# A change to a kernel

A Trainium2 kernel in raw Bass. Each change is traced through the code before it is run; then its result is given, and at the end why.

## The inputs

From the reference program:

~~~python
kernel_name = 'mk_decoder_preln_d4_seqx_r8_3357f6'
~~~

The reference program's inputs, by name, type and shape:

~~~text
x: float32 [8, 128, 128]
ctx_1024: float32 [8, 128, 128]
mask_BxSxS2_bf0: bool [8, 128, 128]
L0_attn_Wq: float32 [128, 1024]
L0_attn_Wkv: float32 [128, 64]
L0_attn_null_kv: float32 [64]
L0_attn_Wout: float32 [1024, 128]
L0_xattn_Wk: float32 [128, 128]
L0_xattn_bk: float32 [128]
L0_xattn_Wq: float32 [128, 128]
L0_xattn_bq: float32 [128]
L0_xattn_Wv: float32 [128, 128]
L0_xattn_bv: float32 [128]
L0_xattn_W1: float32 [128, 512]
L0_xattn_b1: float32 [512]
L0_xattn_W2: float32 [512, 128]
L0_xattn_b2: float32 [128]
L0_ffn_w_gate: float32 [512, 128]
L0_ffn_w_up: float32 [512, 128]
L0_ffn_w_down: float32 [128, 512]
L1_attn_in_proj_w: float32 [644, 128]
L1_attn_conv_w: float32 [384, 4]
L1_attn_conv_b: float32 [384]
L1_attn_init_states: float32 [4, 64, 64]
L1_attn_dt_bias: float32 [4]
L1_attn_A_log: float32 [4]
L1_attn_D: float32 [4]
L1_attn_norm_w: float32 [256]
L1_attn_out_proj_w: float32 [128, 256]
L1_xattn_wq_w: float32 [128, 128]
L1_xattn_wq_b: float32 [128]
L1_xattn_wk_w: float32 [128, 128]
L1_xattn_wk_b: float32 [128]
L1_xattn_wv_w: float32 [128, 128]
L1_xattn_wv_b: float32 [128]
L1_xattn_wo_w: float32 [128, 128]
L1_xattn_wo_b: float32 [128]
L1_ffn_router_scale: float32 [128]
L1_ffn_router_w: float32 [128, 8]
L1_ffn_gating_w: float32 [8, 2, 256, 128]
L1_ffn_linear_w: float32 [8, 256, 128]
L1_ffn_per_expert_scale: float32 [8]
L2_attn_Wq: float32 [128, 768]
L2_attn_Wk: float32 [128, 768]
L2_attn_Wv: float32 [128, 1536]
L2_attn_Wg: float32 [128, 1536]
L2_attn_Wo: float32 [1536, 128]
L2_attn_conv_q: float32 [768, 4]
L2_attn_conv_k: float32 [768, 4]
L2_attn_conv_v: float32 [1536, 4]
L2_attn_Wgk: float32 [128, 12]
L2_attn_Wb: float32 [128, 12]
L2_attn_b_b: float32 [12]
L2_attn_A_log: float32 [12]
L2_attn_dt_bias: float32 [12]
L2_attn_g_norm_weight: float32 [128]
L2_xattn_w_q: float32 [128, 128]
L2_xattn_b_q: float32 [128]
L2_xattn_w_k: float32 [128, 128]
L2_xattn_b_k: float32 [128]
L2_xattn_w_v: float32 [128, 128]
L2_xattn_b_v: float32 [128]
L2_xattn_w_o: float32 [128, 128]
L2_xattn_b_o: float32 [128]
L2_ffn_router_w: float32 [64, 128]
L2_ffn_correction_bias: float32 [64]
L2_ffn_up_w: float32 [64, 128, 64]
L2_ffn_down_w: float32 [64, 64, 128]
L2_ffn_shared_up_w: float32 [128, 256]
L2_ffn_shared_down_w: float32 [256, 128]
L3_attn_w_r: float32 [128, 128]
L3_attn_w_k: float32 [128, 128]
L3_attn_w_v: float32 [128, 128]
L3_attn_w_g: float32 [128, 128]
L3_attn_w_o: float32 [128, 128]
L3_attn_time_maa_k: float32 [128]
L3_attn_time_maa_v: float32 [128]
L3_attn_time_maa_r: float32 [128]
L3_attn_time_maa_g: float32 [128]
L3_attn_time_decay: float32 [16]
L3_attn_time_faaaa: float32 [16]
L3_attn_ln_g: float32 [128]
L3_attn_ln_b: float32 [128]
L3_xattn_Wq: float32 [128, 128]
L3_xattn_Wk: float32 [128, 128]
L3_xattn_Wv: float32 [128, 128]
L3_xattn_Wo: float32 [128, 128]
L3_ffn_W1: float32 [8, 128, 512]
L3_ffn_b1: float32 [8, 512]
L3_ffn_W2: float32 [8, 512, 128]
L3_ffn_b2: float32 [8, 128]
L3_ffn_Wr: float32 [128, 8]
L3_ffn_br: float32 [8]
~~~

## The kernel

This version passes the check below. Parts that the changes do not touch are left out, as marked.

~~~python
import numpy as np
import concourse.bass as bass
from concourse import mybir
F32 = mybir.dt.float32
BF16 = mybir.dt.bfloat16
U8 = mybir.dt.uint8
ALU = mybir.AluOpType
ACT = mybir.ActivationFunctionType
X = mybir.AxisListType.X
B, T, D = 8, 128, 128
H, HD = 16, 8
TOK = B * T
HALF = 512
# ... lines 14 to 31 left out
def has_unit(i, r, back, per, units=None):
    units = B // 2 * per if units is None else units
    return not isinstance(i, int) or 0 <= per * i + r - back < units
class Stage:
# ... lines 36 to 43 left out
    def sb(self, name, shape, dtype=F32):
        return self.nc.alloc_sbuf_tensor(f"{self.name}_{name}", shape, dtype)
    def sem(self, name):
        return self.nc.alloc_semaphore(f"{self.name}_{name}")
class Pack:
    def __init__(self, tile, places, loaded):
        self.tile, self.places, self.loaded = tile, places, loaded
    def __getitem__(self, name):
        at, rows, cols = self.places[name]
        return self.tile[0:rows, at:at + cols]
class Net:
    pass
def bc(ap, axis, n):
    a = ap.unsqueeze(axis)
    shape = list(a.shape)
    shape[axis] = n
    return a.to_broadcast(shape)
def rows_of(ap, n):
    return ap.rearrange("p (a b) -> p a b", a=n)
def layer_norm(nc, g, st, loads, awaited):
    norm = Norm(nc, g, st, name="first_")
# ... lines 65 to 91 left out
def turn_context(nc, g, loads):
    with Stage(nc, "context") as st:
        ctx = st.sb("ctx", [T, B, D])
        loaded, turned = st.sem("loaded"), st.sem("turned")
        with nc.Block() as block:
# ... lines 97 to 105 left out
            def _(pe):
                pe.wait_ge(g.const.loaded, 16)
                pe.wait_ge(loaded, 16)
                for half in range(2):
                    for j in range(4):
                        last = nc.tensor.transpose(g.bank[half][:, j * T:(j + 1) * T], ctx[:, 4 * half + j, :], g.ident)
                    last.then_inc(turned, 1)
            @block.scalar
            def _(act):
                for half in range(2):
                    act.wait_ge(turned, half + 1)
                    nc.scalar.activation(g.ctxT[:, half * HALF:(half + 1) * HALF], g.bank[half][:], ACT.Copy)
            @block.vector
            def _(dve):
                dve.wait_ge(g.const.loaded, 16)
                dve.wait_ge(g.x_loaded, 16)
                nc.vector.tensor_copy(g.ident_bf[:], g.ident)
# ... lines 123 to 135 stand in the diff
        name = "ahead_" if ahead else name
        (self.var_ready, self.rstd_ready, self.h_ready, self.turned, self.hT_kept) = (
            st.sem(name + s) for s in ("var_ready", "rstd_ready", "h_ready", "turned", "hT_kept"))
        self.stats, self.moments, self.var, self.rstd, self.power = g.norm_scratch
        self.rooted, self.scaled, self.kept = 0, 0, 0
        if not ahead:
            self.scaled, self.kept = g.norm_scaled, g.norm_kept
            self.rooted = max(g.norm_rooted, self.scaled)
            g.norm_rooted, g.norm_scaled, g.norm_kept = 0, 0, 0
    def take_moments(self, dve, half, eps=1e-5):
# ... lines 146 to 154 left out
        b = slice(4 * half, 4 * half + 4)
        nc.vector.tensor_scalar(self.var[:, b], self.moments[:, b, 1], eps, None, ALU.add).then_inc(self.var_ready, 1)
    def invert(self, pool, half):
        if half < self.rooted:
            return
        b = slice(4 * half, 4 * half + 4)
        pool.wait_ge(self.var_ready, half + 1 - self.rooted)
        self.nc.gpsimd.tensor_tensor(self.rstd[:, b], self.var[:, b], self.power[:, b], ALU.pow).then_inc(self.rstd_ready, 1)
    def scale(self, dve, half):
        nc, g = self.nc, self.g
        if half < self.scaled:
# ... lines 166 to 168 left out
        for n in range(4 * half, 4 * half + 4):
            nc.vector.tensor_scalar(g.h[:, n, :], g.x[:, n, :], self.moments[:, n, 0:1], self.rstd[:, n:n + 1],
                                    ALU.subtract, ALU.mult).then_inc(self.h_ready, 1)
    def turn(self, pe, half, bank):
        if half < self.kept:
            return
        for j in range(4):
            if half >= self.scaled:
                pe.wait_ge(self.h_ready, 4 * (half - self.scaled) + j + 1)
            last = self.nc.tensor.transpose(bank[:, j * T:(j + 1) * T], self.g.h[:, 4 * half + j, :], self.g.ident)
        last.then_inc(self.turned, 1)
    def await_turned(self, engine, half):
        if half >= self.kept:
            engine.wait_ge(self.turned, half + 1 - self.kept)
    def keep(self, act, half, bank):
# ... lines 184 to 186 left out
        self.nc.scalar.activation(self.g.hT[:, half * HALF:(half + 1) * HALF], bank[:], ACT.Copy).then_inc(self.hT_kept, 1)
# ... lines 188 to 190 left out
def multi_query_attention(nc, g, w, st):
    NH, DH, Q = 16, 64, 4
# ... lines 193 to 195 left out
    norm, ahead = Norm(nc, g, st), Norm(nc, g, st, ahead=True)
    qT, kvT, kv = st.sb("qT", [128, NH // 2, TOK]), st.sb("kvT", [128, B, W]), st.sb("kv", [T, B, DH])
    causal, null_wide = st.sb("causal", [T, W], BF16), st.sb("null_wide", [128, T])
    top, shift, sums, inv = (st.sb(s, [T, 4, Q]) for s in ("top", "shift", "sums", "inv"))
    p, pT, oT = st.sb("p", [T, 4, Q, W]), st.sb("pT", [T, 3, Q * T]), st.sb("oT", [128, 4, 2 * T])
    (made, kept_act, kept_dve, null_ready, null_done, scored, shifted, exped, inverted, normed, turned, pT_kept_act,
     pT_kept_dve, mixed, oT_kept, projected, added) = (
        st.sem(s) for s in ("made", "kept_act", "kept_dve", "null_ready", "null_done", "scored", "shifted", "exped",
                            "inverted", "normed", "turned", "pT_kept_act", "pT_kept_dve", "mixed", "oT_kept",
# ... lines 205 to 222 left out
    def queries(i):
        j, half = (Q0.index(i), 0) if i in Q0 else (Q1.index(i), 1)
        return qT[:, j, half * HALF:(half + 1) * HALF]
# ... lines 226 to 230 left out
    with nc.Block() as block:
# ... lines 232 to 252 left out
        def _(pe):
            def make(i, lhsT, half):
                if i >= 4:
                    await_kept(pe, i - 4)
                nc.tensor.matmul(part(i)[:], lhsT, g.hT[:, half * HALF:(half + 1) * HALF], start=True, stop=True).then_inc(made, 1)
# ... lines 258 to 267 left out
            def scores(s):
# ... lines 269 to 279 left out
                if s >= 3:
                    pe.wait_ge(exped, s - 2)
# ... lines 282 to 290 left out
                last.then_inc(scored, 1)
            def turn(m):
# ... lines 293 to 297 left out
                last.then_inc(turned, 1)
            def mix(m):
# ... lines 300 to 307 left out
                last.then_inc(mixed, 1)
# ... lines 309 to 344 left out
            for s in range(2, UNITS + 6):
# ... lines 346 to 353 left out
                if s == 32:
                    pe.wait_ge(exped, 30)
                    ahead.turn(pe, 0, bank[4])
        @block.scalar
        def _(act):
            def keep_hT(half):
                act.wait_ge(norm.turned, half + 1)
                nc.scalar.activation(g.hT[:, half * HALF:(half + 1) * HALF], part(3 * half)[:], ACT.Copy).then_inc(kept_act, 1)
            def keep_queries(i):
                act.wait_ge(made, MADE.index(i) + 1)
                nc.scalar.activation(queries(i), part(i)[:], ACT.Copy).then_inc(kept_act, 1)
            def weigh(s):
                act.wait_ge(shifted, s + 1)
                if s >= 4:
                    act.wait_ge(turned, s - 3)
# ... lines 369 to 375 left out
                last.then_inc(exped, 1)
            def keep_turned(m):
                act.wait_ge(turned, m + 1)
                if m >= 3:
                    act.wait_ge(mixed, m - 2)
                nc.scalar.activation(pT[:, m % 3, :], tps[:], ACT.Copy).then_inc(pT_kept_act, 1)
# ... lines 382 to 401 left out
        def _(dve):
            def keep_keys(i, half):
                dve.wait_ge(made, MADE.index(i) + 1)
                nc.vector.tensor_copy(keys(half), rows_of(part(i)[:], 4)).then_inc(kept_dve, 1)
# ... lines 406 to 408 left out
            def keep_values(i, half):
                dve.wait_ge(made, MADE.index(i) + 1)
                nc.vector.tensor_tensor(kv[:, 4 * half:4 * half + 4, :], rows_of(part(i)[:, 0:4 * DH], 4),
                                        bc(w["null_row"][:, 0:DH], 1, 4), ALU.subtract).then_inc(kept_dve, 1)
            def find_shift(s):
                dve.wait_ge(scored, s + 1)
                nc.vector.tensor_reduce(top[:, s % 4, :].rearrange("p (a j) -> p a j", a=2), both_banks(s), X, ALU.max)
                dve.drain()
                nc.vector.tensor_scalar(shift[:, s % 4, :], top[:, s % 4, :], -SCALE, None, ALU.mult).then_inc(shifted, 1)
            def invert(m):
                dve.wait_ge(exped, m + 1)
                nc.vector.reciprocal(inv[:, m % 4, :], sums[:, m % 4, :]).then_inc(inverted, 1)
            def keep_turned(m):
                dve.wait_ge(turned, m + 1)
                if m >= 3:
                    dve.wait_ge(mixed, m - 2)
                nc.vector.tensor_copy(pT[:, m % 3, :], tps[:]).then_inc(pT_kept_dve, 1)
            def keep_mixed(m):
                dve.wait_ge(mixed, m + 1)
# ... lines 428 to 456 left out
            for s in range(2, UNITS + 6):
# ... lines 458 to 470 left out
                if s == 29:
                    dve.wait_ge(norm.turned, 2)
                    ahead.scale(dve, 0)
    g.norm_scaled, g.norm_kept = 1, 1
def small_head_attention(nc, g, w, st, scale, keys_from, mask=None, mask_source=None, out_weight=None):
    LAST = B + 3
    G = 4
    carries = out_weight is not None
# ... lines 479 to 497 stand in the diff
    mix, o_bank, top_bank = bank[0], bank[1][:, 0:T], bank[3][:, 0:T]
    turned_bank, out_bank = bank[4], bank[5][:, 0:D]
    hT_bank, q_bank, k_bank, v_bank = (bank[0], bank[4]), (bank[2], bank[5]), (bank[1], bank[6]), (bank[3], bank[7])
    keys_here = keys_from is g.hT
    last_bias = "bo" in w.places and out_weight is not None
    def half_of(t, half):
        return t[:, half * HALF:(half + 1) * HALF]
    with nc.Block() as block:
        @block.sync
        def _(sp):
            start_loads(sp, st.loads, [])
        @block.gpsimd
        def _(pool):
            if mask_source is not None:
                pool.wait_ge(g.mask_loaded, 16)
                nc.gpsimd.tensor_scalar(mask_source[0][:], mask_source[1][:], NEG, None, ALU.mult).then_inc(mask_ready, 1)
            pool.wait_ge(w.loaded, 16)
# ... lines 515 to 522 stand in the diff
            norm.invert(pool, 1)
            for b in range(4, B):
# ... lines 525 to 536 stand in the diff
        def _(pe):
            def make_keys(half):
                nc.tensor.matmul(k_bank[half][:], w["wk"], half_of(keys_from, half), start=True, stop=True).then_inc(k_made, 1)
            def make_values(half):
                nc.tensor.matmul(v_bank[half][:], g.ident, bc(w["bv"], 1, 4), start=True, stop=False, skip_group_check=True)
                for j in range(4):
# ... lines 543 to 545 left out
                last.then_inc(v_made, 1)
            def make_queries(half):
                norm.await_kept(pe, half)
                nc.tensor.matmul(q_bank[half][:], w["wq"], half_of(g.hT, half), start=True, stop=True).then_inc(q_made, 1)
            def scores(n):
                if n == 0:
# ... lines 552 to 562 stand in the diff
                    pe.wait_ge(oT_kept, n - 3)
                if mask is not None:
                    if n == 0 and mask_source is not None:
                        pe.wait_ge(mask_ready, 1)
                    for i in range(G):
                        nc.tensor.matmul(score[i][:], g.ident_bf[:], bc(mask(n), 1, 4), start=True, stop=False)
                for i in range(G):
                    rows = slice(32 * i, 32 * i + 32)
# ... lines 571 to 580 stand in the diff
                    pe.wait_ge(normed, n - 1)
                if n >= 3 and out_weight is not None:
                    pe.wait_ge(added, n - 2)
                if mask is not None:
                    for i in range(G):
                        nc.tensor.matmul(flip[i][:], mask(n), bc(g.ident_bf[:], 1, 4), start=True, stop=False,
                                         skip_group_check=True)
                for r in range(4):
                    for i in range(G):
                        rows = slice(32 * i, 32 * i + 32)
# ... lines 591 to 600 stand in the diff
            def mix_values(n):
                pe.wait_ge(exped, G * (n + 1))
                if n + 2 < B:
                    pe.wait_ge(topped, G * (n + 2) + 1)
                for R in range(2):
                    for s in range(2):
                        for j in range(4):
                            h = 8 * R + 2 * j + s
                            last = nc.tensor.matmul(mix[32 * j:32 * j + 32, R * T:(R + 1) * T], values[:, n, h, :],
                                                    pT[:, n % 2, h, :], start=(s == 0), stop=(s == 1))
                last.then_inc(mixed, 1)
            def turn_out(n):
                pe.wait_ge(normed, n + 1)
                if n + 3 < B:
                    pe.wait_ge(topped, G * (n + 3) + 2)
# ... lines 616 to 622 stand in the diff
                    pe.wait_ge(exped, G * (n + 2) + 2)
                nc.tensor.matmul(out_bank, oT[:, n * T:(n + 1) * T], out_weight, start=True, stop=True).then_inc(projected, 1)
            def turn_mixed(n):
                pe.wait_ge(raw_kept, n + 1)
                if n + 1 < B:
                    pe.wait_ge(exped, G * (n + 1) + 1)
                for R in range(2):
                    last = nc.tensor.transpose(turned_bank[:, R * T:(R + 1) * T], raw[:, R, :], g.ident)
                last.then_inc(turned, 1)
# ... lines 632 to 636 left out
            if norm.scaled and not norm.kept:
                norm.turn(pe, 0, hT_bank[0])
            make_values(0)
            if not norm.scaled:
# ... lines 641 to 651 left out
            for k in range(1, LAST):
# ... lines 653 to 666 left out
                if carries and k == B:
                    ahead.turn(pe, 0, score[2])
        @block.scalar
        def _(act):
            def keep_keys():
                act.wait_ge(shift_ready, 1)
                act.wait_ge(k_made, 1)
                for r in range(4):
                    nc.scalar.activation(ks[:, r, 0:HALF], k_bank[0][:], ACT.Identity, bias=shift[:, r:r + 1],
                                         scale=g.in_group[:, r:r + 1]).then_inc(k_kept, 1)
            def keep_queries(half):
                act.wait_ge(q_made, half + 1)
                nc.scalar.activation(half_of(qT, half), q_bank[half][:], ACT.Identity, bias=w["bq"]).then_inc(q_kept, 1)
            def keep_values(half):
                act.wait_ge(cleared, half + 1)
                act.wait_ge(v_made, half + 1)
                nc.scalar.activation(slots[:, 32 * half:32 * half + 32], v_bank[half][:].rearrange("p (m s d) -> p m s d", s=2, d=HD),
                                     ACT.Copy).then_inc(v_kept, 1)
            def weigh(n, banks):
                if n >= 2:
                    act.wait_ge(mixed, n - 1)
                for i in banks:
# ... lines 689 to 694 stand in the diff
            def keep_raw(n):
                act.wait_ge(mixed, n + 1)
                nc.scalar.activation(raw[:], rows_of(mix[:, 0:2 * T], 2), ACT.Copy).then_inc(raw_kept, 1)
            if norm.kept:
                keep_queries(0)
            if not keys_here:
# ... lines 701 to 703 left out
                keep_queries(0)
            if keys_here:
                keep_keys()
            keep_values(0)
            norm.keep(act, 1, hT_bank[1])
            keep_queries(1)
# ... lines 710 to 715 stand in the diff
                if 0 <= k - 3 < B:
# ... lines 717 to 722 stand in the diff
                    ahead.keep(act, 0, score[2])
        @block.vector
        def _(dve):
            def find_top(n):
                if n >= 1:
# ... lines 728 to 738 stand in the diff
                nc.vector.reciprocal(inv[:], heads[:, :, 2 * HD:2 * HD + 2])
                dve.drain()
# ... lines 741 to 755 stand in the diff
                    keep_top(k)
                if 0 <= k - 3 < B and out_weight is not None:
                    add(k - 3)
                if 0 <= k - 2 < B:
                    normalise(k - 2)
                if carries and k == 7:
# ... lines 762 to 768 left out
    return oT, ks
def cross_attention(nc, g, w, st):
    small_head_attention(nc, g, w, st, HD ** -0.5, g.ctxT, out_weight=w["wo"])
def masked_cross_attention(nc, g, w, st):
    mask = st.sb("mask", [T, B, T], BF16)
    small_head_attention(nc, g, w, st, HD ** -0.5, g.ctxT, lambda n: mask[:, n, :], (mask, g.mask8), out_weight=w["wo"])
def attention_with_mlp(nc, g, w, st):
# ... lines 776 to 778 left out
    up, kept, down = st.sem("up"), st.sem("kept"), st.sem("down")
    ahead = Norm(nc, g, st, ahead=True)
    ternary = TernaryWeights(nc, g, st)
    with nc.Block() as block:
# ... lines 783 to 786 left out
        def _(pe):
            for m in range(2 * NJ):
# ... lines 789 to 793 left out
                nc.tensor.matmul(bank[m % 6][:], w["w1"][:, j * 128:(j + 1) * 128],
                                 oT[:, half * HALF:(half + 1) * HALF], start=True, stop=True).then_inc(up, 1)
# ... lines 796 to 807 left out
        def _(act):
            for m in range(2 * NJ):
                j, half = m % NJ, m // NJ
                act.wait_ge(up, m + 1)
                nc.scalar.activation(hid[:, j, half * HALF:(half + 1) * HALF], bank[m % 6][:], ACT.Gelu,
                                     bias=w["b1"][:, j:j + 1]).then_inc(kept, 1)
        @block.vector
        def _(dve):
            def add(half):
                b = slice(4 * half, 4 * half + 4)
                dve.wait_ge(down, half + 1)
                nc.vector.tensor_tensor(g.x[:, b, :], g.x[:, b, :], rows_of(bank[6 + half][:], 4), ALU.add)
# ... lines 820 to 828 left out
class TernaryWeights:
    def __init__(self, nc, g, st):
        self.nc, self.g, self.w = nc, g, g.packs["L0_ffn"]
        self.rowsum, self.unit_inv = st.sb("rowsum", [128, 3]), st.sb("unit_inv", [128, 3])
        self.wf = st.sb("wf", [128, 3, HALF])
        self.summed, self.means, self.unit_ready = (st.sem(s) for s in ("rows_summed", "means", "unit_ready"))
    def sum_rows(self, dve):
        nc, w, rowsum = self.nc, self.w, self.rowsum
        dve.wait_ge(w.loaded, 16)
        for j, name in enumerate(("gate", "up", "down")):
            nc.vector.tensor_reduce(rowsum[:, j:j + 1], w[name], X, ALU.add, apply_absolute_value=True)
        dve.drain()
        nc.vector.tensor_scalar(rowsum[:], rowsum[:], 1.0 / (HALF * D), None, ALU.mult).then_inc(self.summed, 1)
# ... lines 842 to 844 left out
    def round_weights(self, dve, bank):
# ... lines 846 to 854 left out
        nc.vector.tensor_scalar(wf[:], wf[:], ROUND, ROUND, ALU.add, ALU.subtract)
        dve.drain()
        nc.vector.tensor_scalar(self.g.ternary_wq[:], wf[:], 1.0, -1.0, ALU.min, ALU.max)
class SoftmaxRouter:
    E = 8
    def __init__(self, nc, g, w, st):
        self.nc, self.g, self.w = nc, g, w
        E = self.E
# ... lines 863 to 865 left out
        self.made, self.centered, self.exped, self.routed, self.combine_turned, self.combT_kept, self.biases = (
            st.sem(s) for s in ("made", "centered", "exped", "routed", "combine_turned", "combT_kept", "biases"))
# ... lines 868 to 889 left out
    def scalar(self, act):
        act.wait_ge(self.centered, 1)
        self.nc.scalar.activation(self.logit[:], self.logit[:], ACT.Exp).then_inc(self.exped, 1)
# ... lines 893 to 898 left out
    def vector(self, dve):
# ... lines 900 to 909 left out
        nc.vector.tensor_tensor(logit[:], logit[:], best[:, :, 0:1].to_broadcast([T, B, E]),
                                ALU.subtract).then_inc(self.centered, 1)
        dve.wait_ge(self.exped, 1)
# ... lines 913 to 924 left out
class RenormedRouter:
    E = 8
    def __init__(self, nc, g, w, st):
        self.nc, self.g, self.w = nc, g, w
        E = self.E
# ... lines 930 to 934 left out
        self.power_set, self.squared, self.rms_ready, self.router_ready, self.made, self.centered, self.exped = (
            st.sem(s) for s in ("power_set", "squared", "rms_ready", "router_ready", "made", "centered", "exped"))
# ... lines 937 to 949 left out
    def scalar(self, act):
        act.wait_ge(self.centered, 1)
        self.nc.scalar.activation(self.logit[:], self.logit[:], ACT.Exp).then_inc(self.exped, 1)
# ... lines 953 to 963 left out
    def vector(self, dve):
# ... lines 965 to 975 left out
        nc.vector.tensor_tensor(logit[:], logit[:], best[:, :, 0:1].to_broadcast([T, B, E]),
                                ALU.subtract).then_inc(self.centered, 1)
        dve.wait_ge(self.exped, 1)
# ... lines 979 to 991 left out
class GroupedRouter:
    E, G, SCALE = 64, 8, 2.5
    def __init__(self, nc, g, w, st):
        self.nc, self.g, self.w = nc, g, w
        E, G = self.E, self.G
        self.combine = st.sb("combine", [T, B, E])
        self.score, self.biased, self.chosen, self.rest = (st.sb(s, [T, B, E]) for s in ("score", "biased", "chosen", "rest"))
# ... lines 999 to 1001 left out
        self.made, self.sigmoid_ready, self.routed = st.sem("made"), st.sem("sigmoid_ready"), st.sem("routed")
# ... lines 1003 to 1019 left out
    def score_groups(self, dve, half):
        nc, G = self.nc, self.G
        score, biased, chosen, rest = (self.of(t, half) for t in (self.score, self.biased, self.chosen, self.rest))
# ... lines 1023 to 1038 left out
        nc, G = self.nc, self.G
# ... lines 1040 to 1055 left out
    def choose_experts(self, dve, half):
        nc = self.nc
        biased, rest, best = (self.of(t, half) for t in (self.biased, self.rest, self.best))
# ... lines 1059 to 1064 left out
    def weigh_experts(self, dve, half):
        nc = self.nc
        score, chosen, rest, combine = (self.of(t, half) for t in (self.score, self.chosen, self.rest, self.combine))
# ... lines 1068 to 1081 left out
def many_experts(nc, g, w, st):
    SHARED, TILES, AHEAD, BATCH, RING = 2, 32, 20, 4, 3
    PER_HALF = SHARED + TILES
    UNITS = 2 * PER_HALF
    norm, route = Norm(nc, g, st), GroupedRouter(nc, g, w, st)
# ... lines 1087 to 1092 left out
    (hidden, relued, squared, weighed, summed, y_kept, y_turned, share_turned, share_kept, share_written) = (
        st.sem(s) for s in ("hidden", "relued", "squared", "weighed", "summed", "y_kept", "y_turned", "share_turned",
                            "share_kept", "share_written"))
    share_loaded = [st.sem(f"share_loaded_{r}") for r in range(RING)]
# ... lines 1097 to 1103 left out
    with nc.Block() as block:
# ... lines 1105 to 1182 left out
        def _(act):
# ... lines 1184 to 1191 left out
            def keep_shares(half):
                act.wait_ge(share_turned, half + 1)
                nc.scalar.activation(shareT[:, half, :], bank[6 + half][0:route.E, :], ACT.Copy).then_inc(share_kept, 1)
            def keep_outputs(half):
                act.wait_ge(summed, PER_HALF * (half + 1))
                act.wait_ge(share_written, 32)
                nc.scalar.activation(yT[:, half, :], out[half][:], ACT.Copy).then_inc(y_kept, 1)
# ... lines 1199 to 1250 left out
def gated_experts(nc, g, w, st):
    E, TILES = 8, 2
    norm, route = Norm(nc, g, st), RenormedRouter(nc, g, w, st)
    bank = g.bank
    act_out, aT = st.sb("act_out", [128, 2, TILES, HALF]), st.sb("aT", [128, 2, TILES, HALF])
    hidden, activated, gated, summed, added = (st.sem(s) for s in ("hidden", "activated", "gated", "summed", "added"))
# ... lines 1257 to 1348 left out
def wide_experts(nc, g, w, st):
    E, TILES = 8, 4
    norm, route = Norm(nc, g, st), SoftmaxRouter(nc, g, w, st)
    bank = g.bank
    rows, shift = st.sb("rows", [E * TILES, 128]), st.sb("shift", [128, E * TILES])
    aT = st.sb("aT", [128, 2, TILES, HALF])
    rows_loaded, rows_turned, shift_kept, hidden, activated, summed, added = (
        st.sem(s) for s in ("rows_loaded", "rows_turned", "shift_kept", "hidden", "activated", "summed", "added"))
# ... lines 1357 to 1361 left out
    with nc.Block() as block:
# ... lines 1363 to 1371 left out
        def _(pe):
# ... lines 1373 to 1393 left out
            nc.tensor.transpose(bank[6][:, 0:E * TILES], rows[:], g.ident[0:E * TILES, 0:E * TILES]).then_inc(rows_turned, 1)
# ... lines 1395 to 1409 left out
        def _(act):
            act.wait_ge(rows_turned, 1)
            nc.scalar.activation(shift[:], bank[6][:, 0:E * TILES], ACT.Copy).then_inc(shift_kept, 1)
# ... lines 1413 to 1415 left out
            for m in range(UNITS):
# ... lines 1417 to 1421 left out
                for j in range(TILES):
                    act.wait_ge(hidden, TILES * m + j + 1)
                    nc.scalar.activation(aT[:, u, j, :], up[j][:], ACT.Gelu,
                                         bias=shift[:, TILES * ex + j:TILES * ex + j + 1]).then_inc(activated, 1)
# ... lines 1426 to 1449 left out
def ternary_ffn(nc, g, w, st):
    INNER, PAIRS = HALF, B // 2
    bank, wq, unit = g.bank, g.ternary_wq, g.ternary_unit
    norm, ahead = Norm(nc, g, st), Norm(nc, g, st, ahead=True)
# ... lines 1454 to 1460 left out
    quantised, h_turned, hqT_kept, hidden, silu_ready, prod_ready, inverted, scaled, rounded, prod_turned, prodT_kept, made, added = (
        st.sem(s) for s in ("quantised", "h_turned", "hqT_kept", "hidden", "silu_ready", "prod_ready", "inverted", "scaled",
                            "rounded", "prod_turned", "prodT_kept", "made", "added"))
# ... lines 1464 to 1620 left out
def time_mix(nc, g, w, st):
    bank = g.bank
    QUARTERS, PAIR, GROUP = B // 2, 2 * T, 4
    norm, ahead = Norm(nc, g, st), Norm(nc, g, st, ahead=True)
# ... lines 1625 to 1627 left out
    kT, gateT = st.sb("kT", [D, TOK]), st.sb("gateT", [D, TOK])
# ... lines 1629 to 1643 left out
     var_ready, rstd_ready, rstd_turned, rstdT_kept, spread, scaled, gated, made, added) = (st.sem(x) for x in names)
    R, K, V, G = range(4)
    turn_bank, r_bank, k_bank, v_bank, g_bank = bank[0:2], (bank[2], bank[7]), (bank[3], bank[6]), (bank[4], bank[7]), bank[6:8]
    score, y_bank, c_bank, small_bank, last_bank = bank[0:4], bank[4], bank[5], bank[6], (bank[7], *bank[0:3])
# ... lines 1648 to 1989 left out
def state_space(nc, g, w, st):
    norm = Norm(nc, g, st)
    NH, DH, DS, TAPS = 4, 64, 64, 4
# ... lines 1993 to 1999 left out
    rows = (128, 128, DS, DS)
    proj, raw_kept, convolved, z_made, z_kept, dt_made, pads_set, abs_ready, e_ready, u_ready, log_ready, rate_ready = (
        st.sem(x) for x in ("proj", "raw_kept", "convolved", "z_made", "z_kept", "dt_made", "pads_set", "abs_ready",
                            "e_ready", "u_ready", "log_ready", "rate_ready"))
# ... lines 2004 to 2096 left out
    later = st.sb("later", [T, 2, NH, T])
# ... lines 2098 to 2103 left out
        st.sem(x) for x in ("staged", "exponents", "prods", "decay_ready", "pairs", "summed", "y_made", "rms_ready", "y_ready",
                            "y_turned", "yT_kept", "made", "added"))
    heads = lambda t: t.rearrange("p (h d) -> p h d", h=NH)
    mixed, seg, xps, yps, out = bank[0:2], bank[2:4], bank[4:6], bank[6], bank[7]
# ... lines 2108 to 2229 left out
def delta_rule(nc, g, w, st):
    norm, ahead = Norm(nc, g, st), Norm(nc, g, st, ahead=True)
    NH, DK, DV, TAPS, G, NB = 12, 64, 128, 4, 4, 32
    GROUPS = NH // G
# ... lines 2234 to 2236 left out
    TILES = [M for M in range(8 * GROUPS) if M < 8 or M % 8 < 4]
# ... lines 2238 to 2260 left out
    later, dec, mcoef = (st.sb(x, [T, 2, G, T]) for x in ("later", "dec", "mcoef"))
# ... lines 2262 to 2316 left out
        if M in dve_tiles:
            engine.wait_ge(convolved, dve_tiles.index(M) + 1)
    def tile_done(engine, M):
        if M in dve_tiles:
# ... lines 2321 to 2330 left out
    with nc.Block() as block:
# ... lines 2332 to 2335 left out
        def _(pool):
# ... lines 2337 to 2398 left out
            for hg in range(GROUPS):
                first, more = B * hg, hg + 1 < GROUPS
# ... lines 2401 to 2416 left out
        def _(pe):
# ... lines 2418 to 2451 left out
            def make_gate(k):
                n, hg = k % B, k // B
                if n == 0:
                    pe.wait_ge(scaled, B * hg + B)
# ... lines 2456 to 2475 left out
            def keys(k):
# ... lines 2477 to 2489 left out
                for j in range(2):
                    for e in range(2):
                        rows = slice(64 * e, 64 * e + 64)
# ... lines 2493 to 2495 left out
            def decays(k):
# ... lines 2497 to 2504 left out
                nc.tensor.matmul(bank_seg[u], g.tables["gt"], later[:, u, :, :], start=True, stop=True).then_inc(seg_made, 1)
# ... lines 2506 to 2624 left out
            for hg in range(GROUPS):
                first, more = B * hg, hg + 1 < GROUPS
# ... lines 2627 to 2664 left out
        def _(act):
            def scale_taps(M):
# ... lines 2667 to 2678 left out
                nc.scalar.activation(tile_of(M), projected(M), ACT.Copy, scale=taps[:, 3:4]).then_inc(tapped, 1)
# ... lines 2680 to 2693 left out
            def keep_norms_T(hg, r):
                act.wait_ge(normed, 4 * hg + 2 * r + 2)
                after(act, norms_turned, 2 * hg + r)
                nc.scalar.activation(norms_T[:], bank_norm[:, 0:2 * T], ACT.Copy).then_inc(norms_T_kept, 1)
# ... lines 2698 to 2725 left out
            def keep_join(hg, half):
                act.wait_ge(join_made, 2 * hg + half + 1)
                nc.scalar.activation(joined[BLOCKS[3], 4 * half:4 * half + 4, :, :].rearrange("p b h s -> p (b h s)"),
                                     bank_join[half][BLOCKS[3], :], ACT.Copy).then_inc(join_kept_too, 1)
            def keep_lower(hg, b):
                act.wait_ge(lower_ready, hg + 1)
                after(act, carry_made, B * hg)
                nc.scalar.activation(half_inverse[BLOCKS[b], :, :, BLOCKS[b]].rearrange("p b h s -> p (b h) s"),
                                     lower_c[BLOCKS[b], :, :].rearrange("p s q -> p q s"), ACT.Copy).then_inc(lower_kept, 1)
# ... lines 2735 to 2740 left out
            def keep_carry(k):
# ... lines 2742 to 2745 left out
                nc.scalar.activation(carried[64:128, k % 2, :, :], rows_of(bank_carry[64:128, 0:256], G), ACT.Copy).then_inc(carry_kept, 1)
            def keep_far(k):
                act.wait_ge(far_made, k + 1)
                nc.scalar.activation(AT[0:64, k % B, :, 64:128], rows_of(bank_carry[0:64, 0:256], G), ACT.Copy).then_inc(far_kept, 1)
            def keep_z(k):
                act.wait_ge(y_made, k + 1)
                after(act, o_made, k)
                nc.scalar.activation(z, flat(bank_y), ACT.Copy).then_inc(z_kept, 1)
# ... lines 2754 to 2757 left out
            def keep_yT(k):
                act.wait_ge(o_turned, k + 1)
                after(act, out_made, k)
                nc.scalar.activation(yT, flat(out_of(k)), ACT.Copy).then_inc(yT_kept, 1)
# ... lines 2762 to 2790 left out
            for hg in range(GROUPS):
                first, more = B * hg, hg + 1 < GROUPS
# ... lines 2793 to 2836 left out
        def _(dve):
# ... lines 2838 to 2888 left out
            def scale_decays(k):
# ... lines 2890 to 2896 left out
                nc.vector.tensor_tensor(dec[:, u, :, :], flat(bank_seg[u]), mcoef[:, u, :, :], ALU.mult).then_inc(scaled, 1)
# ... lines 2898 to 2947 left out
            def keep_low(hg, half):
                dve.wait_ge(low_made, 2 * hg + half + 1)
                after(dve, carry_made, B * hg)
                nc.vector.tensor_copy(half_inverse[BLOCKS[1], 4 * half:4 * half + 4, :, 0:NB].rearrange("p b h s -> p (b h) s"),
                                      rows_of(bank_join[half][BLOCKS[1], :], 16)).then_inc(low_kept, 1)
# ... lines 2953 to 3019 left out
            for hg in range(GROUPS):
                first, more = B * hg, hg + 1 < GROUPS
# ... lines 3022 to 3026 left out
                for k in range(first + 1, first + B):
# ... lines 3028 to 3038 left out
                for s in range(B + 3):
                    k = first + s
# ... lines 3041 to 3056 left out
                    if more and s == B + 1:
                        scale_decays(first + B)
                        decayed_keys(first + B)
# ... lines 3060 to 3076 left out
def build(nc, dram, out, layouts, first=0, last=12):
    g = Net()
    g.dram = dram
    g.banks = nc.alloc_psum_tensor("banks", [128, 8, HALF], F32)
    g.bank = [g.banks[:, n, :] for n in range(8)]
    g.bank_bf = [t[:].bitcast(BF16) for t in g.bank]
    sb = nc.alloc_sbuf_tensor
    g.x, g.h = sb("x", [T, B, D], F32), sb("h", [T, B, D], F32)
# ... lines 3085 to 3091 stand in the diff
        sb(f"norm_{n}", [T, B], F32) for n in ("var", "rstd", "power")]
    x_loaded, stored = nc.alloc_semaphore("x_loaded"), nc.alloc_semaphore("stored")
    g.x_loaded = x_loaded
    g.norm_rooted, g.norm_scaled, g.norm_kept = 0, 0, 0
    g.ternary_wq, g.ternary_unit = sb("ternary_wq", [128, 3, HALF], BF16), sb("ternary_unit", [128, 3], F32)
    g.region_a = sb("region_a", [128, max(layouts[n][1] for n in ("L1_ffn", "L2_ffn"))], F32)
# ... lines 3098 to 3102 left out
    def place(name):
# ... lines 3104 to 3120 left out
    g.const, g.tables = place("const"), place("tables")
    run = STAGES[first:last]
    packs = g.packs = {name: place(name) for name, _ in run}
    late = {"L1_attn": ["L2_attn"], "L2_xattn": ["L2_ffn", "L3_attn", "L3_xattn", "L3_ffn"]}
    late = {at: [n for n in names if n in packs] if at in packs else [] for at, names in late.items()}
    g.ident = g.const["ident"]
# ... lines 3127 to 3146 left out
def constants():
    r, c = np.arange(128)[:, None], np.arange(128)[None, :]
    f = np.float32
    return [
        ("ident", np.eye(128, dtype=f)),
        ("head", (r // HD == np.arange(H)[None, :]).astype(f)),
# ... lines 3153 to 3178 left out
def every_row(v, rows=128):
    return np.repeat(np.asarray(v).reshape(1, -1), rows, 0)
# ... lines 3181 to 3187 left out
def attention_pieces(weights, biases=None):
# ... lines 3189 to 3192 left out
    bq, bk, bv, bo = biases
    return pieces + [("bq", column(bq)), ("bk", column(bk)), ("bv", every_row(bv)), ("bo", every_row(bo))]
def state_space_pieces(i):
    w_in, conv_w, conv_b = i["L1_attn_in_proj_w"], i["L1_attn_conv_w"], i["L1_attn_conv_b"]
    parts = ((0, 128), (128, 256), (256, 320), (320, 384))
    taps, shift = np.zeros((128, 4, 4), np.float32), np.zeros((128, 4), np.float32)
# ... lines 3199 to 3259 left out
def program(nc, arrays, layouts, first=0, last=12):
# ... lines 3261 to 3272 left out
~~~

## The check

Each version is built for the chip and then run in the instruction-level simulator with its race detector on. The run must end, and the outputs must be finite and agree with the reference within bounds. A version can fail by a data race, a semaphore race, a deadlock, NaN or inf, wrong values, a read of memory that it has not written, or a refusal by the build. The simulator fills memory that was never written with NaN and refuses most reads of bytes that still belong to an earlier tile.

## Change 1, to the kernel above

~~~diff
--- before.py
+++ after.py
@@ -123,13 +123,17 @@
                 nc.vector.tensor_copy(g.causal_bf[:, 0, :], g.const["neg_causal"])
                 nc.vector.tensor_copy(g.shifted_bf[:, 0, :], g.const["neg_shifted"])
                 nc.vector.tensor_reduce(g.in_group[:], g.const["head"].rearrange("p (i r) -> p r i", r=4), X, ALU.add)
+                nc.vector.tensor_reduce(g.place[:], g.ident.rearrange("p (m d) -> p d m", d=HD), X, ALU.add)
+                dve.drain()
+                nc.vector.tensor_reduce(g.leads[:, 0:1], g.place[:, 0:3], X, ALU.add)
+                nc.vector.tensor_scalar(g.leads[:, 1:2], g.place[:, 0:1], -1.0, 1.0, ALU.mult, ALU.add)
+                dve.drain()
+                nc.vector.tensor_scalar(g.parts[:], g.in_group[:], g.leads[:, 0:1], -1.0, ALU.mult, ALU.mult)
+                dve.drain()
+                nc.vector.tensor_copy(g.minus_bf[:], bc(g.parts[:], 2, T))
             @block.gpsimd
             def _(pool):
-                nc.gpsimd.memset(g.ones_slots[:], 0.0)
                 nc.gpsimd.memset(g.norm_scratch[4][:], -0.5)
-                pool.drain()
-                for s in range(4):
-                    nc.gpsimd.memset(g.ones_slots[:, s, s * HD:(s + 1) * HD], 1.0)
 class Norm:
     def __init__(self, nc, g, st, ahead=False, name="norm_"):
         self.nc, self.g = nc, g
@@ -479,19 +483,20 @@
     norm = Norm(nc, g, st)
     ahead = Norm(nc, g, st, ahead=True) if carries else None
     ks, values = st.sb("ks", [128, 4, TOK]), st.sb("values", [T, B, H, 4 * HD])
-    shift, kT, minus = st.sb("shift", [128, 4]), st.sb("kT", [128, HALF]), st.sb("minus", [128, 4, T])
+    shift, kT = st.sb("shift", [128, 4]), st.sb("kT", [128, HALF])
     slots = values[:].rearrange("p b (j s) (t d) -> p (b j) (s t) d", s=2, d=HD)[:, :, 0::5, :]
     counters = values[:].rearrange("p b (j s) d -> p (b j) (s d)", s=2)[:, :, 2 * HD::4 * HD + 1]
     qT, oT = st.sb("qT", [128, TOK]), st.sb("oT", [128, TOK])
-    top, topT = st.sb("top", [T, 128]), st.sb("topT", [128, T])
+    top, first, later = st.sb("top", [T, H]), st.sb("first", [128, T], BF16), st.sb("later", [128, T])
+    second, topT = st.sb("second", [128, T], BF16), st.sb("topT", [128, T], BF16)
     pT, raw = st.sb("pT", [T, 2, H, T]), st.sb("raw", [128, 2, T])
     inv, o = st.sb("inv", [T, H // 2, 2]), st.sb("o", [T, H // 2, 2, HD])
-    (cleared, shift_ready, minus_ready, mask_ready, q_made, q_kept, k_made, k_kept, k_kept_too,
-     kT_kept, v_made, v_kept, biased, scored, topped, top_turned, topT_kept, flipped, exped, mixed, raw_kept, turned,
+    (cleared, shift_ready, mask_ready, q_made, q_kept, k_made, k_kept, k_kept_too,
+     kT_kept, v_made, v_kept, biased, scored, topped, top_turned, first_kept, later_kept, topT_kept, flipped, exped, mixed, raw_kept, turned,
      normed, o_turned, oT_kept, projected, added) = (
-        st.sem(s) for s in ("cleared", "shift_ready", "minus_ready", "mask_ready", "q_made",
+        st.sem(s) for s in ("cleared", "shift_ready", "mask_ready", "q_made",
                             "q_kept", "k_made", "k_kept", "k_kept_too", "kT_kept", "v_made", "v_kept", "biased", "scored",
-                            "topped", "top_turned", "topT_kept", "flipped", "exped", "mixed", "raw_kept", "turned",
+                            "topped", "top_turned", "first_kept", "later_kept", "topT_kept", "flipped", "exped", "mixed", "raw_kept", "turned",
                             "normed", "o_turned", "oT_kept", "projected", "added"))
     bank = g.bank
     score, flip = bank[0:4], bank[4:8]
@@ -515,8 +520,6 @@
             nc.gpsimd.tensor_tensor(shift[:], g.in_group[:], w["bk"].to_broadcast([128, 4]), ALU.mult).then_inc(shift_ready, 1)
             for b in range(4):
                 nc.gpsimd.memset(values[:, b, :, :], 0.0)
-            nc.gpsimd.memset(top[:], 0.0)
-            nc.gpsimd.tensor_scalar(minus[:], bc(g.in_group[:], 2, T), -1.0, None, ALU.mult).then_inc(minus_ready, 1)
             pool.drain()
             nc.gpsimd.memset(counters[:, 0:32, :], 1.0).then_inc(cleared, 1)
             norm.invert(pool, 0)
@@ -525,12 +528,23 @@
                 nc.gpsimd.memset(values[:, b, :, :], 0.0)
             pool.drain()
             nc.gpsimd.memset(counters[:, 32:64, :], 1.0).then_inc(cleared, 1)
-            pool.wait_ge(kT_kept, 1)
-            nc.gpsimd.tensor_tensor(ks[:, :, HALF:TOK], bc(kT[:], 1, 4), bc(g.in_group[:], 2, HALF),
-                                    ALU.mult).then_inc(k_kept_too, 1)
-            if last_bias:
-                pool.wait_ge(norm.h_ready, 4 * (2 - norm.scaled))
-                nc.gpsimd.tensor_tensor(g.x[:], g.x[:], bc(w["bo"], 1, B), ALU.add).then_inc(biased, 1)
+            for n in range(B):
+                pool.wait_ge(later_kept, n + 1)
+                nc.gpsimd.tensor_scalar(second[:], later[:], g.place[:, 2:3], None, ALU.mult)
+                pool.drain()
+                if n >= 1:
+                    pool.wait_ge(flipped, G * n)
+                nc.gpsimd.tensor_tensor(topT[:], later[:], second[:], ALU.subtract).then_inc(topT_kept, 1)
+                if n < 4:
+                    if n == 0:
+                        pool.wait_ge(kT_kept, 1)
+                    nc.gpsimd.tensor_tensor(ks[:, :, HALF + n * T:HALF + (n + 1) * T], bc(kT[:, n * T:(n + 1) * T], 1, 4),
+                                            bc(g.in_group[:], 2, T), ALU.mult).then_inc(k_kept_too, 1)
+                if n in (1, 4) and last_bias:
+                    b = slice(0, 4) if n == 1 else slice(4, 8)
+                    if n == 1:
+                        pool.wait_ge(norm.h_ready, 4 * (2 - norm.scaled))
+                    nc.gpsimd.tensor_tensor(g.x[:, b, :], g.x[:, b, :], bc(w["bo"], 1, 4), ALU.add).then_inc(biased, 1)
             if carries:
                 ahead.invert(pool, 0)
         @block.tensor
@@ -552,11 +566,11 @@
                     pe.wait_ge(q_kept, 1)
                     pe.wait_ge(k_kept, 4)
                     pe.wait_ge(v_kept, 1)
-                if n == 4:
+                if n >= 4:
                     pe.wait_ge(q_kept, 2)
-                    pe.wait_ge(k_kept_too, 1)
+                    pe.wait_ge(k_kept_too, n - 3)
                 if n >= 1:
-                    pe.wait_ge(topT_kept, n)
+                    pe.wait_ge(later_kept, n)
                 if n >= 3:
                     pe.wait_ge(raw_kept, n - 2)
                 if n >= 4:
@@ -571,10 +585,8 @@
                     nc.tensor.matmul(score[i][:], qT[rows, n * T:(n + 1) * T], ks[rows, :, n * T:(n + 1) * T],
                                      start=mask is None, stop=True).then_inc(scored, 1)
             def flip_scores(n):
-                pe.wait_ge(topT_kept, n + 1)
                 if n == 0:
                     pe.wait_ge(v_kept, 2)
-                    pe.wait_ge(minus_ready, 1)
                 if n >= 1:
                     pe.wait_ge(exped, G * n)
                 if n >= 2:
@@ -591,10 +603,11 @@
                         nc.tensor.matmul(flip[i][:, r * T:(r + 1) * T], ks[rows, r, n * T:(n + 1) * T],
                                          qT[rows, n * T:(n + 1) * T], start=(mask is None and r == 0), stop=False,
                                          skip_group_check=True)
+                pe.wait_ge(topT_kept, n + 1)
                 for r in range(4):
                     for i in range(G):
                         rows = slice(32 * i, 32 * i + 32)
-                        last = nc.tensor.matmul(flip[i][:, r * T:(r + 1) * T], minus[rows, r, :], topT[rows, :],
+                        last = nc.tensor.matmul(flip[i][:, r * T:(r + 1) * T], g.minus_bf[rows, r, :], topT[rows, :],
                                                 start=False, stop=True, skip_group_check=True)
                         if r == 3:
                             last.then_inc(flipped, 1)
@@ -616,7 +629,7 @@
                 nc.tensor.transpose(o_bank, o[:].rearrange("p m s d -> p (m s d)"), g.ident).then_inc(o_turned, 1)
             def turn_top(n):
                 pe.wait_ge(topped, G * (n + 1))
-                nc.tensor.transpose(top_bank, top[:], g.ident).then_inc(top_turned, 1)
+                nc.tensor.transpose(top_bank, bc(top[:], 2, HD), g.ident).then_inc(top_turned, 1)
             def project(n):
                 pe.wait_ge(oT_kept, n + 1)
                 if n + 2 < B:
@@ -689,6 +702,11 @@
                     act.wait_ge(flipped, G * n + i + 1)
                     nc.scalar.activation(pT[:, n % 2, 4 * i:4 * i + 4, :], rows_of(flip[i][:], 4), ACT.Exp,
                                          scale=scale).then_inc(exped, 1)
+            def keep_first(n):
+                act.wait_ge(top_turned, n + 1)
+                if n >= 1:
+                    act.wait_ge(later_kept, n)
+                nc.scalar.activation(first[:], top_bank, ACT.Copy, scale=g.leads[:, 1:2]).then_inc(first_kept, 1)
             def keep_out(n):
                 act.wait_ge(o_turned, n + 1)
                 nc.scalar.activation(oT[:, n * T:(n + 1) * T], o_bank, ACT.Copy).then_inc(oT_kept, 1)
@@ -710,6 +728,7 @@
             act.wait_ge(k_made, 2)
             nc.scalar.activation(kT[:], k_bank[1][:], ACT.Identity, bias=w["bk"]).then_inc(kT_kept, 1)
             keep_values(1)
+            keep_first(0)
             for k in range(1, LAST):
                 if 0 <= k - 1 < B:
                     weigh(k - 1, (0, 1))
@@ -717,6 +736,8 @@
                     keep_out(k - 3)
                 if 0 <= k - 2 < B:
                     keep_raw(k - 2)
+                if k < B:
+                    keep_first(k)
                 if 0 <= k - 1 < B:
                     weigh(k - 1, (2, 3))
                 if carries and k == B:
@@ -728,11 +749,13 @@
                     dve.wait_ge(top_turned, n)
                 for i in range(G):
                     dve.wait_ge(scored, G * n + i + 1)
-                    nc.vector.tensor_reduce(top[:, 32 * i:32 * i + 32:HD], rows_of(score[i][:], 4), X,
+                    nc.vector.tensor_reduce(top[:, 4 * i:4 * i + 4], rows_of(score[i][:], 4), X,
                                             ALU.max).then_inc(topped, 1)
             def keep_top(n):
-                dve.wait_ge(top_turned, n + 1)
-                nc.vector.tensor_copy(topT[:], top_bank).then_inc(topT_kept, 1)
+                dve.wait_ge(first_kept, n + 1)
+                if n >= 1:
+                    dve.wait_ge(topT_kept, n)
+                nc.vector.tensor_tensor(later[:], top_bank, first[:], ALU.subtract).then_inc(later_kept, 1)
             def normalise(n):
                 dve.wait_ge(turned, n + 1)
                 heads = rows_of(turned_bank[:, 0:2 * T], H // 2)
@@ -741,15 +764,14 @@
                 nc.vector.tensor_tensor(o[:], heads[:, :, 0:2 * HD].rearrange("p m (s d) -> p m s d", s=2),
                                         bc(inv[:], 3, HD), ALU.mult).then_inc(normed, 1)
             def add(n):
-                if n == 0 and last_bias:
-                    dve.wait_ge(biased, 1)
+                if n % 4 == 0 and last_bias:
+                    dve.wait_ge(biased, n // 4 + 1)
                 dve.wait_ge(projected, n + 1)
                 nc.vector.tensor_tensor(g.x[:, n, :], g.x[:, n, :], out_bank, ALU.add).then_inc(added, 1)
             norm.take_moments(dve, 0)
             norm.take_moments(dve, 1)
             norm.scale(dve, 0)
             norm.scale(dve, 1)
-            dve.wait_ge(minus_ready, 1)
             for k in range(LAST):
                 if k < B:
                     find_top(k)
@@ -3085,7 +3107,9 @@
     g.hT, g.ctxT = sb("hT", [D, TOK], F32), sb("ctxT", [D, TOK], F32)
     g.ident_bf = sb("ident_bf", [T, T], BF16)
     g.causal_bf, g.shifted_bf = sb("causal_bf", [T, 1, T], BF16), sb("shifted_bf", [T, 1, T], BF16)
-    g.in_group, g.ones_slots = sb("in_group", [128, 4], F32), sb("ones_slots", [T, 4, 32], F32)
+    g.in_group, g.place, g.leads, g.parts = (sb(s, [128, n], F32) for s, n in (("in_group", 4), ("place", HD), ("leads", 2),
+                                                                          ("parts", 4)))
+    g.minus_bf = sb("minus_bf", [128, 4, T], BF16)
     g.mask8 = sb("mask8", [T, B, T], U8)
     g.mask_loaded = nc.alloc_semaphore("mask_loaded")
     g.norm_scratch = [sb("norm_stats", [T, B, 6], F32), sb("norm_moments", [T, B, 2], F32)] + [
~~~

### Trace

1. Hunks in order:
 - `turn_context`: DVE builds `g.place` [128,8], `g.leads` [128,2], `g.parts` [128,4] and bf16 `g.minus_bf` [128,4,128]. The pool `ones_slots` fills go.
 - Declarations: `minus` and `minus_ready` go. `top` becomes [128,16]; `first`, `later`, `second` and bf16 `topT` appear, with `first_kept` and `later_kept`.
 - Pool: the memset of `top` goes. A loop of 8 makes `second` and `topT`, four quarters of `ks`, and the bias in two halves.
 - PE: `scores` waits `k_kept_too >= n-3` and `later_kept >= n`. `flip_scores` waits for `topT_kept` later, and `turn_top` transposes a broadcast.
 - ACT: `keep_first` reads bank 3.
 - DVE: `find_top` writes 4 contiguous columns, `keep_top` subtracts, `add` waits at n=0 and n=4, and the `minus_ready` wait goes.
 - `build`: new allocations.

2. Is the constant algebra right? `g.ident` viewed as `p (m d) -> p d m` and summed over m gives place[p,d]=1 where p%8=d. After a drain, leads0 is the sum of places 0..2, so it is 1 for p%8<3, and leads1 = 1-place0. After another drain, parts = -in_group*leads0, then a drain, then the copy. The Trainium skill's VectorE page says same-engine read-after-write is unsafe without a fence; each dependent pair here has `dve.drain()` between. `in_group` is written before the first of them. Shapes [128,8] from [128,8,16] and [128,1] from [128,3] agree.

3. Are the values rebuilt? The transpose of `bc(top[:],2,HD)` has 16*8=128 columns, so bank row p holds head p//8, value t. Row p%8=0: first=0, later=t, second=0, topT=bf16(t). Row 1: first=bf16(t), later=t-bf16(t), topT=bf16 of that residual. Row 2: second=bf16(residual), and topT is what remains. Rows 3 to 7 hold finite numbers met by zero weights. For i=1, r=2 the live rows are 48,49,50, head 6, which is 4i+r. `find_top` puts score[1], r=2 into column 6. The three parts restore about 24 bits, including for large masked tops.

4. Does any unwritten byte get read? `top` columns 4i..4i+3 for i=0..3 cover all 16, so the lost memset left no gap. `first`, `later`, `second` and `topT` are full-width writes before use. The globals are written in an earlier Block. Printed lines show no remaining reader of `ones_slots`; hidden lines cannot be checked.

5. Operands: the flip matmul has bf16 on both sides with 32 rows at matching start partitions. DVE `later` takes one PSUM input and one SBUF input, and PSUM is only read by it. Pool touches only SBUF. ACT takes a [128,1] fp32 scale. The transpose input is a 3-D pattern with step 0 on the last axis; partitions still come from dim 0. Other transposes flatten theirs, and the Trainium skill does not say how the builder checks this operand's shape, so a small doubt remains.

6. Can bank 3 collide? `turn_top(n)` waits `topped >= 4(n+1)`, so DVE has read score[3]. ACT reads after `top_turned n+1`; DVE reads after `first_kept n+1`; `scores(n+1)` writes after `later_kept >= n+1`. For n=0: PE, ACT, DVE, PE in a chain. For n=7 no scores follow. The later wait covers both readers, because DVE itself waited for ACT.

7. Buffer reuse. `first`: keep_first(n) waits `later_kept n`. `later`: keep_top(n) waits `topT_kept n`, incremented by the pool instruction that last reads `later`. `second`: its next write waits `later_kept n+2`, behind `topT_kept n+1`, and its own read follows `pool.drain()`. `topT`: pool at n waits `flipped 4n`, i.e. flip n-1 finished; at n=7 this is 28. `top`: find_top(n) keeps its `top_turned n` wait.

8. Does moving the `topT_kept` wait expose banks 4..7? At n=0, `v_kept 2` follows `norm.keep(1)`, `keep_queries(1)` and the kT activation on ACT; the Trainium skill calls the ACT queue strict FIFO, so banks 4,5,6,7 have been read. At n=3: `exped 12`, `normed 2` and `added 1` cover flip's own readers, normalise(1) in bank 4 and add(0) in bank 5. Those are the readers, so nothing relied on the moved wait.

9. Quarters of `ks`: pool n=0..3 write columns 512+128n and bring `k_kept_too` to 1..4. scores(4) waits 1, scores(7) waits 4, and flip of the same n follows its scores. For n=0 pool waits `kT_kept`. Correct column for each count.

10. Bias: pool n=1 waits h_ready for all remaining scales, adds to x[0:4], biased=1; add(0) waits 1. Pool n=4 adds x[4:8], biased=2; add(4) waits 2. DVE adds to x[0..3] meanwhile use other bytes. The `h_ready` wait at n=1 also precedes n=4 on pool.

11. Is there a cycle? Middle trip k=4. ACT: weigh(3,(0,1)), keep_out(1), keep_raw(2), keep_first(4), weigh(3,(2,3)). keep_first(4) needs scores(4) and turn_top(4). scores(4) needs `later_kept 4` (DVE trip 3), `k_kept_too 1`, `raw_kept 2`, `oT_kept 1`, all earlier. flip(3) needs `exped 12`, `topT_kept 4`, `normed 2`, `added 1`, all from earlier DVE, ACT and Pool trips. PE's loop body is hidden, so its order is not known; what counts is whether anything possibly before turn_top(4) needs weigh(3,(2,3)). mix(2) needs exped 12; turn_mixed(2) needs 13; project(1) needs 14; the first pair gives 14. None needs 15 or 16. keep_out and keep_raw stand before keep_first, so either placement of turn_top progresses.

12. First and last trips. keep_first(0) comes after all ACT preparation; pool reaches n=0 after both `cleared` increments, so keep_values(1) is free. At DVE k=7 `ahead` may need pool's invert, which stands behind pool n=7: `later_kept 8` comes from keep_top(7), before it on DVE, and `flipped 28` is flip(6), needing `normed 5` and `added 4` from DVE trip 6. Pool then reaches `ahead.invert`. No cycle found.

13. Weighing: each new semaphore has one incrementing engine and thresholds that rise in order. The riskiest new access is ACT's read of bank 3, closed by `pe.wait_ge(later_kept, n)` behind DVE's `first_kept` wait. The residual risks are the hidden PE order and the broadcast transpose operand. The forecast is that the version passes.

Verdict before the run: it passes the check (chance of passing: 82 in 100).

### Result

The version was refused by the build.

~~~text
AssertionError: matmul: the stationary operand (lhsT) lowers to [[16, 128], [1, 16], [0, 8]], which must be a [K, M] pattern with exactly one free dimension (got 3 dims including the partition dim); slice or rearrange lhsT so its free dims merge (the compiler back end: "RHS AP can only have one free dimension")
  line 800, in attention_with_mlp: oT, hid = small_head_attention(nc, g, w, st, 1.0, g.hT, lambda n: g.shifted_bf[:, 0, :])
  line 550, in small_head_attention: @block.tensor
  line 664, in _: turn_top(0)
  line 632, in turn_top: nc.tensor.transpose(top_bank, bc(top[:], 2, HD), g.ident).then_inc(top_turned, 1)
~~~

## Trying a fix

Step 5 left this operand in doubt. The pattern [[16, 128], [1, 16], [0, 8]] is `bc(top[:], 2, HD)`: steps 1 and 0 cannot merge into one free dimension. `turn_top` needs a stored 128-column copy, made by DVE before the fourth `topped` count.

~~~diff
--- before.py
+++ after.py
@@ -489,4 +489,5 @@
     qT, oT = st.sb("qT", [128, TOK]), st.sb("oT", [128, TOK])
     top, first, later = st.sb("top", [T, H]), st.sb("first", [128, T], BF16), st.sb("later", [128, T])
+    wide_top = st.sb("wide_top", [T, 128])
     second, topT = st.sb("second", [128, T], BF16), st.sb("topT", [128, T], BF16)
     pT, raw = st.sb("pT", [T, 2, H, T]), st.sb("raw", [128, 2, T])
@@ -630,5 +631,5 @@
             def turn_top(n):
                 pe.wait_ge(topped, G * (n + 1))
-                nc.tensor.transpose(top_bank, bc(top[:], 2, HD), g.ident).then_inc(top_turned, 1)
+                nc.tensor.transpose(top_bank, wide_top[:], g.ident).then_inc(top_turned, 1)
             def project(n):
                 pe.wait_ge(oT_kept, n + 1)
@@ -750,6 +751,9 @@
                 for i in range(G):
                     dve.wait_ge(scored, G * n + i + 1)
-                    nc.vector.tensor_reduce(top[:, 4 * i:4 * i + 4], rows_of(score[i][:], 4), X,
-                                            ALU.max).then_inc(topped, 1)
+                    found = nc.vector.tensor_reduce(top[:, 4 * i:4 * i + 4], rows_of(score[i][:], 4), X, ALU.max)
+                    if i < G - 1:
+                        found.then_inc(topped, 1)
+                dve.drain()
+                nc.vector.tensor_copy(rows_of(wide_top[:], H), bc(top[:], 2, HD)).then_inc(topped, 1)
             def keep_top(n):
                 dve.wait_ge(first_kept, n + 1)
~~~

The transpose now takes a plain [128, 128] tile. Each round still raises `topped` by four; the last count follows the drain and the copy, so it covers the bank 3 read. `find_top` waits for `top_turned` before either tile is rewritten. The tile adds 512 bytes per partition, less than the change freed. The build stopped early, so a fault in the hidden PE order or the new Pool work may still show; a pass is the likelier outcome. Chance of passing: 81 in 100.

The patched version passed the check.

The run confirms that the build accepts `wide_top[:]` as the transpose's operand and that the four counts of `topped` still suffice in the simulator; the patched version was not run on a chip. The patch cures the fault and keeps the three-part bf16 tops. It gives up part of the change: a 128-column tile returns beside `top`, and DVE drains and copies before each round's fourth count. No run tested the change's other hunks singly.

## Why change 1 failed

The rule that lhsT has exactly one free dimension comes from the builder's message. The Trainium skill's TensorE page gives a transpose as `out = in.T @ identity` and a matmul as `lhsT.T @ rhs`, so the data is the stationary operand. Two free dims with counts above 1 merge only where the outer step equals the inner step times the inner count; here 0 * 8 = 0 against 1. Before the change, `top[:]` was a plain [T, 128] operand.

On a chip. The build refuses this version, so no program exists and nothing reaches a chip.

The trace in hindsight. Step 5 went wrong. It saw "a 3-D pattern with step 0 on the last axis", noted that "Other transposes flatten theirs", and still let the operand through with "a small doubt". Its remark that "partitions still come from dim 0" settles the partition dim alone. The step did not ask which matmul operand the data becomes, or whether its free dims merge.

The printed code pointed the way. `o[:]` is rearranged to `p (m s d)` for its transpose, and `raw[:, R, :]`, `mask(n)` and `g.minus_bf[rows, r, :]` each give a stationary operand one free dim. The printed broadcasts in matmuls, such as `bc(w["bv"], 1, 4)` and `bc(g.ident_bf[:], 1, 4)`, stand in the moving place.

Step 13 did list the broadcast operand as a residual risk, but ranked the bank 3 read as the riskiest new access. Steps 6 and 7, on bank 3 and buffer reuse, hold, and the patched version rests on the same chain.

To carry over. When a change feeds a view with more than one free dim as the data of a TensorE transpose or as lhsT, write out its step and count pairs and check that the free dims merge into one. Where both counts are above 1, a step-0 axis inside a step-1 axis does not merge, even where the column count is right.
